# A change to a kernel

A Trainium2 kernel in Tile for eight cores. Each change is traced through the code before it is run; then its result is given, and at the end why.

## The inputs

From the reference program:

~~~python
kernel_name = 'mk_decoder_postln_d1_seqx_r8_1d619e'
~~~

The reference program's inputs, by name, type and shape, before any split over the cores:

~~~text
x: bfloat16 [4, 256, 128]
ctx_1024: bfloat16 [4, 256, 128]
L0_attn_w_qkv: bfloat16 [128, 384]
L0_attn_b_qkv: bfloat16 [384]
L0_attn_w_out: bfloat16 [128, 128]
L0_attn_b_out: bfloat16 [128]
L0_xattn_Wq: bfloat16 [128, 128]
L0_xattn_bq: bfloat16 [128]
L0_xattn_Wk: bfloat16 [128, 128]
L0_xattn_bk: bfloat16 [128]
L0_xattn_Wv: bfloat16 [128, 128]
L0_xattn_bv: bfloat16 [128]
L0_xattn_Wo: bfloat16 [128, 128]
L0_xattn_bo: bfloat16 [128]
L0_ffn_router_w: bfloat16 [16, 128]
L0_ffn_gate_up_w: bfloat16 [16, 128, 256]
L0_ffn_down_w: bfloat16 [16, 128, 128]
L0_ffn_shared_gate_w: bfloat16 [256, 128]
L0_ffn_shared_up_w: bfloat16 [256, 128]
L0_ffn_shared_down_w: bfloat16 [128, 256]
~~~

## The kernel

This version passes the check below.

~~~python
import ml_dtypes
import numpy as np
import concourse.bass as bass
from concourse import mybir
AF = mybir.ActivationFunctionType
ALU = mybir.AluOpType
AX = mybir.AxisListType
dt = mybir.dt
F32, F16, BF16 = dt.float32, dt.float16, dt.bfloat16
SHIFT = 6.5
NEG = -30000.0
R8 = 8 ** -0.5
DEN_LO, DEN_HI = 2e-3, 6e4
PMAX = 0x7B80
def input_shard_spec():
    return {
        "x": (("core_a", "core_b"), None, None),
        "ctx_1024": (("core_a", "core_b"), None, None),
    }
def _tables():
    p = np.arange(128)
    eye = np.eye(128)
    perm = np.zeros((128, 128))
    perm[p ^ 4, p] = 1.0
    k, q = np.arange(64)[:, None], np.arange(64)[None, :]
    nb = np.zeros((128, 2, 64))
    nb[:64, 0] = np.where(k <= q, 0.0, NEG)
    nb[:64, 1] = np.where(q <= k, 0.0, NEG)
    ii = np.zeros((128, 128))
    ii[:64] = np.concatenate([np.eye(64), np.eye(64)], 1)
    hm = (p[:, None] // 8 % 4 == np.arange(4)[None, :]).astype(np.float32)
    inv = 1.0 / 10000.0 ** (2.0 * (p % 4).astype(np.float32) / 8.0)
    ang = inv[:, None] * np.arange(256, dtype=np.float32)[None, :]
    cos, sin = np.cos(ang), np.sin(ang) * np.where(p % 8 < 4, -1.0, 1.0)[:, None]
    f = lambda *a: np.concatenate(a, 1).astype(np.float16)
    b = lambda *a: np.concatenate(a, 1).astype(ml_dtypes.bfloat16).view(np.float16)
    ch = np.concatenate([hm.view(np.float16), f(hm)], 1)
    return ch, np.concatenate([f(eye, nb.reshape(128, 128), ii), b(perm)], 1), f(cos, sin)
def kernel(tc, ins, outs):
    nc = tc.nc
    out = outs[0][:, :, :]
    ins = {k: v[tuple(slice(None) for _ in v.shape)] for k, v in ins.items()}
    with tc.sbuf_pool(name="sb", bufs=1) as sb, tc.psum_pool(name="ps", bufs=1) as ps:
        every = sb.tile([128, 1024], BF16, name="every")
        with tc.manual_schedule():
            body = _Body(tc, nc, ins, sb, ps, every)
            mine = body.run()
        with tc.If(body.flag < 4096):
            body.safe()
        with tc.collective(replica_groups=[list(range(8))], shared_outs=[every[:]], sems=1) as cc:
            (recv,) = cc.sems
            cc.remote_dma_broadcast_einops(every[:], mine[:], remote_sem=recv, repeat="R (a b) f -> S (R a) (b f)", sizes={"b": 8})
            cc.wait_inc(recv, 16, acquire=[every[:]])
        nc.sync.dma_start(out=out.rearrange("b s f -> (b s f)").rearrange("(p k) -> p k", p=128), in_=every[:])
class _Body:
    def __init__(self, tc, nc, ins, sb, ps, every):
        self.tc, self.nc, self.ins, self.sb, self.ps, self.every = tc, nc, ins, sb, ps, every
        self.sfx = ""
    def T(self, shape, dtype, name):
        return self.sb.tile(shape, dtype, name=name + self.sfx)
    def M(self, shape=(128, 512), dtype=F32):
        return self.ps.tile(list(shape), dtype, name="m", tag="m", bufs=2)
    def D(self, shape=(128, 2, 512), dtype=F32):
        return self.ps.tile(list(shape), dtype, name="D", tag="D", bufs=3)
    def warm(self, ap, n):
        for _ in range(n):
            w = ap.shape[-1]
            rhs = self.wz[:].unsqueeze(1).broadcast_to([128, w // 128, 128])
            self.nc.tensor.matmul(ap.rearrange("p (a b) -> p a b", b=128), lhsT=self.wz[:], rhs=rhs, start=True, stop=True)
    def clamp(self, p):
        p = p.bitcast(dt.int16)
        self.nc.vector.tensor_scalar(out=p, in0=p, scalar1=PMAX, scalar2=None, op0=ALU.min)
    def attn_out(self, po, rc, pt, between=lambda: None):
        DVE, PE = self.nc.vector, self.nc.tensor
        DVE.reciprocal(out=rc, in_=po[:, :, 8])
        on = self.T([128, 16, 8], F16, "on")
        DVE.tensor_tensor(out=on[:], in0=po[:, :, 0:8], in1=rc.unsqueeze(2).broadcast_to([128, 16, 8]), op=ALU.mult)
        between()
        PE.transpose(pt[:], on[:].rearrange("p h d -> p (h d)"), self.id16)
        oT = self.T([128, 128], F16, "oT")
        DVE.tensor_copy(out=oT[:], in_=pt[:])
        return oT
    def rstd(self, py):
        ACT, PE = self.nc.scalar, self.nc.tensor
        sq = self.T([128, 128], F16, "sq")
        ACT.activation(sq[:], py[:, 0], AF.Square, scale=128 ** -0.5)
        PE.matmul(py[:, 1], lhsT=self.onesm[:], rhs=sq[:], start=True, stop=True)
        lr = self.T([128, 2, 128], F32, "lr")
        ACT.activation(lr[:, 0], py[:, 1], AF.Ln, bias=1e-5)
        ACT.activation(lr[:, 1], lr[:, 0], AF.Exp, scale=-0.5)
        return lr[:, 1]
    def run(self):
        nc, ins, T, M, D = self.nc, self.ins, self.T, self.M, self.D
        PE, ACT, DVE, POOL, SP = nc.tensor, nc.scalar, nc.vector, nc.gpsimd, nc.sync
        chnp, c1np, c2np = _tables()
        chd = nc.inline_tensor(chnp, name="tab_ch")
        c1d = nc.inline_tensor(c1np, name="tab_c1")
        c2d = nc.inline_tensor(c2np, name="tab_c2")
        xo = T([128, 2, 128], BF16, "xo")
        ch = T([128, 12], F16, "ch")
        c1 = T([128, 512], F16, "c1")
        wqkv = T([128, 384], BF16, "wqkv")
        bqkv = T([128, 384], BF16, "bqkv")
        ctx = T([128, 2, 128], BF16, "ctx")
        wx = T([128, 4, 128], BF16, "wx")
        c2 = self.c2 = T([128, 2, 256], F16, "c2")
        wout = T([128, 128], BF16, "wout")
        bx = T([128, 5, 128], BF16, "bx")
        rw = T([16, 128], BF16, "rw")
        sgu = T([128, 2, 2, 128], BF16, "sgu")
        sd = T([128, 2, 128], BF16, "sd")
        gu = self.gu = T([128, 16, 256], BF16, "gu")
        dw = self.dw = T([128, 16, 128], BF16, "dw")
        def row(k):
            return ins[k].rearrange("(o e) -> o e", o=1)
        own = self.own = T([128, 128], F16, "own")
        DVE.memset(own[:], 0.0)
        DVE.memset(bqkv[:], 0.0)
        SP.dma_start(out=xo[:], in_=ins["x"][0].rearrange("(p t) d -> p t d", t=2))
        ACT.dma_start(out=wqkv[:], in_=ins["L0_attn_w_qkv"])
        SP.dma_start(out=bqkv[0:1, :], in_=row("L0_attn_b_qkv"))
        SP.dma_start(out=ch[:], in_=chd[:])
        SP.dma_start(out=ctx[:], in_=ins["ctx_1024"][0].rearrange("(t p) d -> p t d", p=128))
        SP.dma_start(out=c1[:], in_=c1d[:])
        SP.dma_start(out=wx[:, 0, :], in_=ins["L0_xattn_Wk"])
        SP.dma_start(out=c2[:].rearrange("p a b -> p (a b)"), in_=c2d[:])
        SP.dma_start(out=wout[:], in_=ins["L0_attn_w_out"])
        SP.dma_start(out=wx[:, 2, :], in_=ins["L0_xattn_Wq"])
        SP.dma_start(out=wx[:, 1, :], in_=ins["L0_xattn_Wv"])
        SP.dma_start(out=wx[:, 3, :], in_=ins["L0_xattn_Wo"])
        SP.dma_start(out=sgu[:, 0], in_=ins["L0_ffn_shared_gate_w"].rearrange("(t p) d -> p t d", p=128))
        SP.dma_start(out=sgu[:, 1], in_=ins["L0_ffn_shared_up_w"].rearrange("(t p) d -> p t d", p=128))
        SP.dma_start(out=sd[:], in_=ins["L0_ffn_shared_down_w"].rearrange("c (t s) -> c t s", t=2))
        SP.dma_start(out=rw[:], in_=ins["L0_ffn_router_w"])
        for a, b in ((0, 6), (6, 11), (11, 16)):
            SP.dma_start(out=gu[:, a:b], in_=ins["L0_ffn_gate_up_w"][a:b].rearrange("e d h -> d e h"))
        for g in range(4):
            SP.dma_start(out=dw[:, 4 * g:4 * g + 4], in_=ins["L0_ffn_down_w"][4 * g:4 * g + 4].rearrange("e h c -> h e c"))
        hmf = ch[:, 0:8].bitcast(F32)
        hm = ch[:, 8:12]
        id16 = self.id16 = c1[:, 0:128]
        ii = self.ii = c1[0:64, 256:384]
        pm = c1[:, 384:512].bitcast(BF16)
        ACT.preload_act_table_set("natural_log_exp_and_others")
        wz = self.wz = T([128, 128], BF16, "wz")
        DVE.memset(wz[:], 0.0)
        ones = self.ones = T([128, 256], BF16, "ones")
        DVE.memset(ones[:], 1.0)
        DVE.memset(bx[:], 0.0)
        bp = T([128, 2, 16, 2, 4], BF16, "bp")
        DVE.memset(bp[:], 0.0)
        half = self.half = DVE.snap(DVE.partition_id() % 2)
        v9 = self.v9 = T([128, 16, 9], F16, "v9")
        vn = self.vn = T([128, 4, 2, 2, 9], F16, "vn")
        pN = self.pN = T([128, 4, 2, 128], F16, "pN")
        cv9 = self.cv9 = T([128, 2, 16, 9], F16, "cv9")
        DVE.memset(v9[:], 1.0)
        DVE.memset(vn[:], 0.0)
        for c in range(2):
            DVE.memset(vn[64 * c:64 * c + 64, :, :, c, 8], 1.0)
        onesm = self.onesm = T([128, 128], F16, "onesm")
        DVE.memset(onesm[:], 1.0)
        floor = self.floor = T([128, 16, 9], BF16, "floor")
        DVE.memset(floor[:], 0.0)
        DVE.memset(floor[:, :, 8], 1e-30)
        ib = self.ib = T([128, 128], BF16, "ib")
        POOL.memset(ib[:], 1.0)
        POOL.affine_select(out=own[0:64], in_=own[0:64], compare_op=ALU.is_ge, fill=NEG, base=64, pattern=[[-1, 128]], channel_multiplier=1)
        POOL.affine_select(out=own[64:128], in_=own[64:128], compare_op=ALU.is_ge, fill=NEG, base=0, pattern=[[1, 128]], channel_multiplier=-1)
        POOL.affine_select(out=ib[:], in_=ib[:], compare_op=ALU.is_equal, fill=0.0, base=0, pattern=[[-1, 128]], channel_multiplier=1)
        rows = ["L0_xattn_bk", "L0_attn_b_out", "L0_xattn_bq", "L0_xattn_bv", "L0_xattn_bo"]
        for n in (0, 2, 1, 4):
            POOL.dma_start(out=bx[0:1, n, :], in_=row(rows[n]))
        POOL.memset(pN[:], 0.0)
        poff = POOL.snap(POOL.partition_id() % 2 * 64)
        nbm = self.nbm = T([64, 64], F16, "nbm")
        POOL.tensor_copy(out=nbm[:], in_=c1[0:64, bass.ds(poff + 128, 64)])
        for n, b in enumerate((0, 2)):
            b4 = bx[0:1, b, :].rearrange("p (h a d) -> p h a d", h=16, a=2)
            POOL.tensor_copy(out=bp[0:1, n, :, 0, :], in_=b4[:, :, 1, :])
            POOL.tensor_copy(out=bp[0:1, n, :, 1, :], in_=b4[:, :, 0, :])
        POOL.dma_start(out=bx[0:1, 3, :], in_=row(rows[3]))
        POOL.memset(cv9[:], 1.0)
        bkp = bp[:, 0].rearrange("p h a d -> p (h a d)")
        bqp = bp[:, 1].rearrange("p h a d -> p (h a d)")
        rec = self.rec = T([128, 32], F32, "rec")
        aoff = self.aoff = ACT.snap(64 - ACT.partition_id() % 2 * 64)
        pkk = D((128, 512))
        sO = [D(), D()]
        def own_mask(j, n):
            PE.matmul(sO[j // 2][:, j % 2, 256 * n:256 * n + 256].rearrange("p (i q) -> p i q", i=2), lhsT=ib[:],
                      rhs=own[:].unsqueeze(1).broadcast_to([128, 2, 128]), start=(n == 0), stop=False)
        self.warm(pkk[:, 0:512], 1)
        self.warm(pkk[:, 0:256], 1)
        for m in range(4):
            own_mask(m // 2, m % 2)
        pxt = M((128, 256), BF16)
        for t in range(2):
            PE.transpose(pxt[:, 128 * t:128 * t + 128], xo[:, t, :], ib[:])
        for m in range(4, 6):
            own_mask(m // 2, m % 2)
        pq = M((128, 128))
        PE.matmul(pq[:], lhsT=bqkv[:, 0:128], rhs=ones[:, 0:128], start=True, stop=False)
        xT = self.xT = T([128, 256], BF16, "xT")
        tok = pxt[:].rearrange("p (t q) -> p q t", t=2)
        DVE.tensor_copy(out=xT[:, 0:128].rearrange("p (q t) -> p q t", t=2), in_=tok[:, bass.ds(half * 64, 64)])
        DVE.tensor_copy(out=xT[:, 128:256].rearrange("p (a q t) -> p a q t", a=2, t=2),
                        in_=tok[:, bass.ds(64 - half * 32, 32)].unsqueeze(1).broadcast_to([128, 2, 32, 2]))
        PE.matmul(pq[:], lhsT=wqkv[:, 0:128], rhs=xT[:, 0:128], start=False, stop=True)
        PE.matmul(pkk[:, 0:192], lhsT=bqkv[:, 128:256], rhs=ones[:, 0:192], start=True, stop=False)
        PE.matmul(pkk[:, 0:128], lhsT=wqkv[:, 128:256], rhs=xT[:, 0:128], start=False, stop=False)
        PE.matmul(pkk[:, 128:192], lhsT=wqkv[:, 128:256], rhs=xT[:, 128:192], start=False, stop=True)
        for m in range(6, 8):
            own_mask(m // 2, m % 2)
        qbd = self.qbd = T([128, 4, 128], F16, "qbd")
        kT = self.kT = T([128, 192], F16, "kT")
        qbn = self.qbn = T([128, 4, 64], F16, "qbn")
        for n in range(2):
            DVE.tensor_tensor(out=qbd[:, 2 * n:2 * n + 2], in0=pq[:].unsqueeze(1).broadcast_to([128, 2, 128]),
                              in1=hm[:, 2 * n:2 * n + 2].unsqueeze(2).broadcast_to([128, 2, 128]), op=ALU.mult)
        DVE.tensor_copy(out=qbn[:], in_=qbd[:, :, bass.ds(64 - half * 64, 64)])
        ACT.activation(kT[:], pkk[:, 0:192], AF.Copy)
        pv2 = M((128, 512))
        pv = pv2[:, 0:256].rearrange("p (a b) -> p a b", a=2)
        for n in range(2):
            for j in range(4):
                r = slice(32 * j, 32 * j + 32)
                PE.matmul(sO[j // 2][:, j % 2, 256 * n:256 * n + 256].rearrange("p (i q) -> p i q", i=2), lhsT=kT[r, 0:128],
                          rhs=qbd[r, 2 * n:2 * n + 2], start=False, stop=(n == 1))
        pO = T([128, 4, 4, 128], F16, "pO")
        sN = [D(), None]
        def nb_scores(t):
            for u in range(2):
                PE.matmul(sN[t][:, u, 0:128].rearrange("p (i q) -> p i q", i=2), lhsT=ii,
                          rhs=nbm[:].unsqueeze(1).broadcast_to([64, 2, 64]), start=True, stop=False)
            for c in range(2):
                for u in range(2):
                    j = 2 * t + u
                    r = slice(32 * j, 32 * j + 32)
                    PE.matmul(sN[t][64 * c:64 * c + 64, u, 0:128].rearrange("p (i q) -> p i q", i=2), lhsT=kT[r, 128:192],
                              rhs=qbn[r, 2 * c:2 * c + 2, :], start=False, stop=True)
        for t, ns in ((0, (0, 1)), (0, (2, 3)), (1, (0, 3))):
            i = slice(ns[0], ns[1] + 1)
            ACT.activation(pO[:, 2 * t:2 * t + 2, i], sO[t][:].rearrange("p j (i q) -> p j i q", i=4)[:, :, i], AF.Exp, scale=R8, bias=-SHIFT)
        pcw = M((128, 4, 128), BF16)
        for t in range(2):
            PE.transpose(pcw[:, t, :], ctx[:, t, :], ib[:])
        for n in range(2):
            PE.transpose(pcw[:, 2 + n, :], wx[:, 0, :], (ib[:], pm)[n])
        for n in range(2):
            PE.matmul(pv[:, n, :], lhsT=xT[:, 128 * n:128 * n + 128], rhs=wqkv[:, 256:384], start=(n == 0), stop=False)
        for n in range(2):
            PE.matmul(pv[:, n, :], lhsT=ones[:, 0:128], rhs=bqkv[:, 256:384], start=False, stop=False)
        pcol = pv2[:, 256:260]
        for n, r in enumerate((bx[:, 1, :], bx[:, 4, :], bx[:, 2, :], bqp)):
            PE.matmul(pcol[:, n:n + 1], lhsT=r, rhs=ones[:, 0:1], start=False, stop=(n == 3))
        nb_scores(0)
        cm = self.cm = T([128, 128], F16, "cm")
        DVE.tensor_scalar(out=cm[:], in0=id16, scalar1=1.0 / 128, scalar2=None, op0=ALU.subtract)
        cw = self.cw = T([128, 8, 128], BF16, "cw")
        DVE.tensor_copy(out=cw[:, 0:4], in_=pcw[:])
        DVE.tensor_copy(out=v9[:, :, 0:8], in_=pv[:, 0].rearrange("p (h d) -> p h d", d=8))
        for c in range(2):
            DVE.tensor_copy(out=vn[64 * c:64 * c + 64, :, :, c, 0:8],
                            in_=pv[64 * c:64 * c + 64, 1].rearrange("p (j c i d) -> p j c i d", j=4, c=2, i=2)[:, :, c])
        bcol = self.bcol = T([128, 4], F32, "bcol")
        DVE.tensor_copy(out=bcol[:], in_=pcol)
        self.clamp(pO[:, 0:2])
        sN[1] = D()
        cT = cw[:, 0:2].rearrange("p a b -> p (a b)")
        pk = M((128, 2, 256))
        PE.matmul(pk[:, 0, :], lhsT=bx[:, 0, :], rhs=ones[:], start=True, stop=False)
        PE.matmul(pk[:, 1, :], lhsT=bkp, rhs=ones[:], start=False, stop=False)
        PE.matmul(pk[:, 0, :], lhsT=cw[:, 2, :], rhs=cT, start=False, stop=False)
        PE.matmul(pk[:, 1, :], lhsT=cw[:, 3, :], rhs=cT, start=False, stop=True)
        nb_scores(1)
        kcs = T([128, 2, 256], F16, "kcs")
        DVE.tensor_tensor(out=kcs[:, 0], in0=pk[:, 0], in1=c2[:, 0], op=ALU.mult)
        self.clamp(pO[:, 2:4])
        kbd = self.kbd = T([128, 4, 256], F16, "kbd")
        bcl = self.bcl = T([128, 2], BF16, "bcl")
        POOL.tensor_copy(out=bcl[:], in_=bcol[:, 0:2])
        qb0 = T([128, 128], F16, "qb0")
        qb = self.qb = T([128, 128], F16, "qb")
        POOL.tensor_scalar(out=qb0[:], in0=c2[:, 0, bass.ds(poff * 2, 128)], scalar1=bcol[:, 2:3], scalar2=None, op0=ALU.mult)
        POOL.tensor_scalar(out=qb[:], in0=c2[:, 1, bass.ds(poff * 2, 128)], scalar1=bcol[:, 3:4], scalar2=None, op0=ALU.mult)
        pcw2 = D((128, 4, 128), BF16)
        for n in range(2):
            PE.transpose(pcw2[:, 1 + n, :], wx[:, 2, :], (ib[:], pm)[n])
        PE.transpose(pcw2[:, 0, :], wx[:, 1, :], ib[:])
        PE.transpose(pcw2[:, 3, :], wout[:], ib[:])
        po = M((128, 16, 9))
        self.pv_own(po, pO, 0)
        near = pN[:].rearrange("p j i q -> p (j i) q")
        for t in range(2):
            ACT.activation(pN[:, 2 * t:2 * t + 2, :, bass.ds(aoff, 64)], sN[t][:, :, 0:128].rearrange("p u (i q) -> p u i q", i=2), AF.Exp, scale=R8, bias=-SHIFT)
        self.pv_own(po, pO, 1)
        for t in range(2):
            self.clamp(near[:, 4 * t:4 * t + 4, bass.ds(64 - half * 64, 64)])
        DVE.tensor_tensor(out=kcs[:, 1], in0=pk[:, 1], in1=c2[:, 1], op=ALU.mult)
        kr = T([128, 256], F16, "kr")
        POOL.tensor_tensor(out=kr[:], in0=kcs[:, 0, :], in1=kcs[:, 1, :], op=ALU.add)
        POOL.tensor_tensor(out=qb[:], in0=qb0[:], in1=qb[:], op=ALU.add)
        self.pv_nb(po)
        ACT.activation(cw[:, 4:8], pcw2[:], AF.Copy)
        s2 = {(0, 0): D(), (0, 1): D()}
        def x_pre(c, ts):
            for i in range(4):
                for j in [2 * t + u for t in ts for u in range(2)]:
                    r = slice(32 * j, 32 * j + 32)
                    PE.matmul(s2[c, j // 2][:, j % 2, 128 * i:128 * i + 128], lhsT=kbd[r, i, 128 * c:128 * c + 128], rhs=qb[r, :],
                              start=(i == 0), stop=False)
        def x_scores(c, ts):
            for i in range(4):
                for j in [2 * t + u for t in ts for u in range(2)]:
                    r = slice(32 * j, 32 * j + 32)
                    PE.matmul(s2[c, j // 2][:, j % 2, 128 * i:128 * i + 128], lhsT=kbd[r, i, 128 * c:128 * c + 128], rhs=q1[r, :],
                              start=False, stop=(i == 3))
        abT = T([128, 5, 128], F16, "abT")
        woc = self.woc = abT[:, 2]
        pab = s2[0, 1]
        PE.matmul(pab[:, 0, 0:256].rearrange("p (a b) -> p a b", a=2), lhsT=cm[:], rhs=cw[:, 5:7], start=True, stop=True)
        PE.matmul(pab[:, 0, 256:384], lhsT=cw[:, 7], rhs=cm[:], start=True, stop=True)
        ACT.activation(abT[:, 0:3], pab[:, 0, 0:384].rearrange("p (a b) -> p a b", a=3), AF.Copy)
        wd = s2[0, 0][:, 0, :]
        pq2 = D((128, 2, 128))
        pya = M((128, 2, 128))
        pt = M((128, 128), F16)
        oT = self.attn_out(po, rec[:, 0:16], pt)
        PE.matmul(pab[:, 1, 0:256].rearrange("p (a b) -> p a b", a=2), lhsT=cw[:, 7], rhs=abT[:, 0:2], start=True, stop=True)
        ACT.activation(abT[:, 3:5], pab[:, 1, 0:256].rearrange("p (a b) -> p a b", a=2), AF.Copy)
        for n, rhs in enumerate((xT[:, 0:128], bcl[:, 0:1].broadcast_to([128, 128]))):
            PE.matmul(pya[:, 0], lhsT=cm[:], rhs=rhs, start=(n == 0), stop=False)
        PE.matmul(pya[:, 0], lhsT=woc, rhs=oT[:], start=False, stop=True)
        for n, rhs in enumerate((xT[:, 0:128], bcl[:, 0:1].broadcast_to([128, 128]))):
            for a in range(2):
                PE.matmul(pq2[:, a, :], lhsT=abT[:, a], rhs=rhs, start=(n == 0 and a == 0), stop=False)
        for a in range(2):
            PE.matmul(pq2[:, a, :], lhsT=abT[:, 3 + a], rhs=oT[:], start=False, stop=(a == 1))
        for i in range(4):
            DVE.tensor_scalar(out=kbd[:, i, :], in0=kr[:], scalar1=hmf[:, i:i + 1], scalar2=None, op0=ALU.mult)
        rs1 = self.rstd(pya)
        wm = M()
        x_pre(0, (0, 1))
        self.warm(wm[:], 2)
        qcs = T([128, 2, 128], F16, "qcs")
        DVE.tensor_tensor(out=qcs[:], in0=pq2[:], in1=c2[:, :, bass.ds(half * 128, 128)], op=ALU.mult)
        qr = T([128, 128], F16, "qr")
        DVE.tensor_tensor(out=qr[:], in0=qcs[:, 0], in1=qcs[:, 1], op=ALU.add)
        q1 = self.q1 = T([128, 128], F16, "q1")
        DVE.tensor_tensor(out=q1[:], in0=qr[:], in1=rs1, op=ALU.mult)
        x_scores(0, (0, 1))
        x1h = self.x1h = T([128, 128], F16, "x1h")
        x1f = T([128, 128], F32, "x1f")
        DVE.tensor_tensor(out=x1f[:], in0=pya[:, 0], in1=rs1, op=ALU.mult)
        DVE.tensor_copy(out=x1h[:], in_=x1f[:])
        x1l = self.x1l = T([128, 128], F16, "x1l")
        POOL.tensor_tensor(out=x1l[:], in0=x1f[:], in1=x1h[:], op=ALU.subtract)
        POOL.memset(self.every[0:1, 0:1], 0.0)
        pX = T([128, 2, 4, 4, 128], F16, "pX")
        def x_exp(c, t, n=1):
            for u in range(n):
                js = slice(2 * t + u, 2 * t + u + 3 - n)
                ACT.activation(pX[:, c, js].rearrange("p j i q -> p j (i q)"), s2[c, t][:, u:u + 3 - n], AF.Exp, scale=R8, bias=-SHIFT)
            for u in range(n):
                self.clamp(pX[:, c, 2 * t + u:2 * t + u + 3 - n])
        x_exp(0, 0)
        s2[1, 0] = D()
        x_pre(1, (0,))
        x_scores(1, (0,))
        pcv = M((128, 2, 128))
        for t in range(2):
            PE.matmul(pcv[:, t, :], lhsT=ones[:, 0:128], rhs=bx[:, 3, :], start=(t == 0), stop=False)
        for t in range(2):
            PE.matmul(pcv[:, t, :], lhsT=cw[:, t, :], rhs=cw[:, 4, :], start=False, stop=(t == 1))
        DVE.tensor_copy(out=cv9[:, :, :, 0:8], in_=pcv[:].rearrange("p t (h d) -> p t h d", d=8))
        pswA = M((128, 7, 128), BF16)
        for a in range(2):
            for t in range(2):
                PE.transpose(pswA[:, 2 * a + t, :], sgu[:, a, t, :], ib[:])
        for t in range(2):
            PE.transpose(pswA[:, 4 + t, :], sd[:, t, :], ib[:])
        PE.transpose(pswA[:, 6, 0:16], rw[:], ib[0:16, 0:16])
        x_exp(0, 1)
        s2[1, 1] = D()
        x_pre(1, (1,))
        x_scores(1, (1,))
        sw = self.sw = T([128, 6, 128], BF16, "sw")
        DVE.tensor_copy(out=sw[:], in_=pswA[:, 0:6, :])
        rwT = self.rwT = T([128, 16], F32, "rwT")
        DVE.tensor_copy(out=rwT[:], in_=pswA[:, 6, 0:16])
        po2 = M((128, 16, 9))
        self.pv_x(po2, pX, 0, 0)
        py2 = D((128, 2, 4, 128))
        wd = py2[:, 1].rearrange("p a b -> p (a b)")
        py2 = py2[:, 0]
        self.warm(wd, 3)
        pwo = M((128, 128))
        PE.matmul(pwo[:], lhsT=wx[:, 3, :], rhs=cm[:], start=True, stop=True)
        self.pv_x(po2, pX, 0, 1)
        x_exp(1, 0)
        wocT = self.wocT = T([128, 128], F16, "wocT")
        DVE.tensor_copy(out=wocT[:], in_=pwo[:])
        self.y2_pre(py2)
        self.warm(wd, 1)
        x_exp(1, 1, 2)
        wd = D()[:, 0, :]
        self.pv_x(po2, pX, 1, 0)
        self.pv_x(po2, pX, 1, 1, 0)
        self.warm(wd[:, 0:384], 1)
        self.pv_x(po2, pX, 1, 1, 1)
        pt = M((128, 128), F16)
        self.warm(wd, 3)
        oT2 = self.attn_out(po2, rec[:, 16:32], pt)
        self.warm(wd, 1)
        self.warm(wd[:, 0:256], 1)
        PE.matmul(py2[:, 0], lhsT=wocT[:], rhs=oT2[:], start=False, stop=True)
        self.warm(wd, 1)
        rs2 = self.rstd(py2)
        self.warm(wd, 3)
        ACT.preload_act_table_set("silu_and_others")
        self.flag_sum()
        return self.ffn(py2, rs2)
    def pv_own(self, po, pO, t):
        if t == 0:
            self.nc.tensor.matmul(po[:], lhsT=self.onesm[:], rhs=self.floor[:], start=True, stop=False)
        for h in range(8 * t, 8 * t + 8):
            self.nc.tensor.matmul(po[:, h, :], lhsT=pO[:, h // 4, h % 4, :], rhs=self.v9[:, h, :], start=False, stop=False)
    def pv_nb(self, po):
        for j in range(4):
            for i in range(2):
                self.nc.tensor.matmul(po[:, 4 * j + i:4 * j + i + 3:2, :], lhsT=self.pN[:, j, i, :], rhs=self.vn[:, j, i],
                                      start=False, stop=(j == 3 and i == 1))
    def pv_x(self, po, pX, c, t, half=None):
        if c == 0 and t == 0:
            self.nc.tensor.matmul(po[:], lhsT=self.onesm[:], rhs=self.floor[:], start=True, stop=False)
        hs = range(8 * t, 8 * t + 8) if half is None else range(8 * t + 4 * half, 8 * t + 4 * half + 4)
        for h in hs:
            self.nc.tensor.matmul(po[:, h, :], lhsT=pX[:, c, h // 4, h % 4, :], rhs=self.cv9[:, c, h, :], start=False, stop=(c == 1 and h == 15))
    def y2_pre(self, py2):
        PE = self.nc.tensor
        PE.matmul(py2[:, 0], lhsT=self.cm[:], rhs=self.x1h[:], start=True, stop=False)
        PE.matmul(py2[:, 0], lhsT=self.cm[:], rhs=self.x1l[:], start=False, stop=False)
        PE.matmul(py2[:, 0], lhsT=self.cm[:], rhs=self.bcl[:, 1:2].broadcast_to([128, 128]), start=False, stop=False)
    def neg_max_rows(self, mx, nm):
        nc, T, M = self.nc, self.T, self.M
        mb = T([128, 48], BF16, "mb" + nm)
        nc.vector.memset(mb[:], 0.0)
        nc.vector.tensor_scalar(out=mb[:, 0:16], in0=mx, scalar1=-1.0, scalar2=None, op0=ALU.mult)
        nc.vector.scalar_tensor_tensor(out=mb[:, 32:48], in0=mx, scalar=-1.0, in1=mb[:, 0:16], op0=ALU.mult, op1=ALU.subtract)
        pm = M((48, 128), BF16)
        nc.tensor.transpose(pm[:], mb[:], self.ib[:])
        row = T([128, 128], BF16, "mrow" + nm)
        nc.vector.memset(row[:], 0.0)
        nc.vector.tensor_copy(out=row[0:48, :], in_=pm[:])
        return row
    def safe(self):
        nc, T, M, D = self.nc, self.T, self.M, self.D
        PE, ACT, DVE, POOL = nc.tensor, nc.scalar, nc.vector, nc.gpsimd
        self.sfx = "_s"
        ib, kT, qbd, qbn, kbd, cm, cw = self.ib, self.kT, self.qbd, self.qbn, self.kbd, self.cm, self.cw
        rows = [slice(32 * j, 32 * j + 32) for j in range(4)]
        mo = T([128, 16], F32, "mo")
        mn = T([128, 16], F32, "mn")
        near = bass.ds(64 - self.half * 64, 64)
        nbf = T([64, 128], F16, "nbf")
        DVE.memset(nbf[:], NEG)
        DVE.tensor_copy(out=nbf[:, near], in_=self.nbm[:])
        pick = T([128, 16], BF16, "pick")
        DVE.tensor_tensor(out=pick[:], in0=ib[:, 0:16], in1=ib[:, 32:48], op=ALU.add)
        for j, r in enumerate(rows):
            s = M((128, 4, 128))
            PE.matmul(s[:], lhsT=self.own[:], rhs=ib[:].unsqueeze(1).broadcast_to([128, 4, 128]), start=True, stop=False)
            for i in range(4):
                PE.matmul(s[:, i, :], lhsT=qbd[r, i, :], rhs=kT[r, 0:128], start=False, stop=(i == 3))
            DVE.tensor_reduce(out=mo[:, 4 * j:4 * j + 4], in_=s[:], axis=AX.X, op=ALU.max)
            s = M((128, 4, 64))
            PE.matmul(s[:], lhsT=nbf[:], rhs=self.ii[:, 0:64].unsqueeze(1).broadcast_to([64, 4, 64]), start=True, stop=False)
            for i in range(4):
                PE.matmul(s[:, i, :], lhsT=qbd[r, i, :], rhs=kT[r, 128:192], start=False, stop=(i == 3))
            DVE.tensor_reduce(out=mn[:, 4 * j:4 * j + 4], in_=s[:], axis=AX.X, op=ALU.max)
        DVE.tensor_tensor(out=mo[:], in0=mo[:], in1=mn[:], op=ALU.max)
        ro = self.neg_max_rows(mo[:], "o")
        rn = T([128, 64], BF16, "rn")
        DVE.tensor_copy(out=rn[:], in_=ro[:, near])
        pickn = T([128, 4, 2, 2, 64], BF16, "pickn")
        for j in range(4):
            for i in range(2):
                DVE.tensor_copy(out=pickn[:, j, i], in_=pick[:, 4 * j + i:4 * j + i + 3:2].unsqueeze(2).broadcast_to([128, 2, 64]))
        pO = T([128, 4, 4, 128], F16, "pO")
        po = M((128, 16, 9))
        for t in range(2):
            s = D()
            for u in range(2):
                j = 2 * t + u
                PE.matmul(s[:, u, :].rearrange("p (i q) -> p i q", i=4), lhsT=ib[:],
                          rhs=self.own[:].unsqueeze(1).broadcast_to([128, 4, 128]), start=True, stop=False)
                for i in range(4):
                    h = 4 * j + i
                    PE.matmul(s[:, u, 128 * i:128 * i + 128], lhsT=pick[:, h:h + 1].broadcast_to([128, 128]), rhs=ro[:], start=False, stop=False)
                PE.matmul(s[:, u, :].rearrange("p (i q) -> p i q", i=4), lhsT=kT[rows[j], 0:128], rhs=qbd[rows[j]], start=False, stop=True)
            ACT.activation(pO[:, 2 * t:2 * t + 2].rearrange("p j i q -> p j (i q)"), s[:], AF.Exp, scale=R8)
            s = D()
            for u in range(2):
                j = 2 * t + u
                PE.matmul(s[:, u, 0:128].rearrange("p (i q) -> p i q", i=2), lhsT=self.ii,
                          rhs=self.nbm[:].unsqueeze(1).broadcast_to([64, 2, 64]), start=True, stop=False)
                for i in range(2):
                    PE.matmul(s[:, u, 64 * i:64 * i + 64], lhsT=pickn[:, j, i].rearrange("p a b -> p (a b)"), rhs=rn[:],
                              start=False, stop=False)
                for c in range(2):
                    PE.matmul(s[64 * c:64 * c + 64, u, 0:128].rearrange("p (i q) -> p i q", i=2), lhsT=kT[rows[j], 128:192],
                              rhs=qbn[rows[j], 2 * c:2 * c + 2, :], start=False, stop=True)
            ACT.activation(self.pN[:, 2 * t:2 * t + 2, :, bass.ds(self.aoff, 64)],
                           s[:, :, 0:128].rearrange("p u (i q) -> p u i q", i=2), AF.Exp, scale=R8)
        self.pv_own(po, pO, 0)
        self.pv_own(po, pO, 1)
        self.pv_nb(po)
        rec = T([128, 32], F32, "rec")
        pt = M((128, 128), F16)
        oT = self.attn_out(po, rec[:, 0:16], pt)
        py = D((128, 4, 128))
        PE.matmul(py[:, 0], lhsT=cm[:], rhs=self.xT[:, 0:128], start=True, stop=False)
        PE.matmul(py[:, 0], lhsT=cm[:], rhs=self.bcl[:, 0:1].broadcast_to([128, 128]), start=False, stop=False)
        PE.matmul(py[:, 0], lhsT=self.woc, rhs=oT[:], start=False, stop=True)
        rs1 = self.rstd(py)
        x1f = T([128, 128], F32, "x1f")
        x1h = T([128, 128], F16, "x1h")
        x1l = T([128, 128], F16, "x1l")
        DVE.tensor_tensor(out=x1f[:], in0=py[:, 0], in1=rs1, op=ALU.mult)
        DVE.tensor_copy(out=x1h[:], in_=x1f[:])
        DVE.tensor_tensor(out=x1l[:], in0=x1f[:], in1=x1h[:], op=ALU.subtract)
        self.x1h, self.x1l = x1h, x1l
        pq2 = M((128, 2, 128))
        for n in range(2):
            PE.matmul(pq2[:, n, :], lhsT=cw[:, 5 + n, :], rhs=x1h[:], start=(n == 0), stop=(n == 1))
        qcs = T([128, 2, 128], F16, "qcs")
        q1 = T([128, 128], F16, "q1")
        DVE.tensor_tensor(out=qcs[:], in0=pq2[:], in1=self.c2[:, :, bass.ds(self.half * 128, 128)], op=ALU.mult)
        DVE.tensor_tensor(out=q1[:], in0=qcs[:, 0], in1=qcs[:, 1], op=ALU.add)
        mx = T([128, 16], F32, "mx")
        for j, r in enumerate(rows):
            for g in range(2):
                s = M((128, 2, 256))
                for i in range(2):
                    PE.matmul(s[:, i, :], lhsT=self.qb[r, :], rhs=kbd[r, 2 * g + i, :], start=(i == 0), stop=False)
                for i in range(2):
                    PE.matmul(s[:, i, :], lhsT=q1[r, :], rhs=kbd[r, 2 * g + i, :], start=False, stop=(i == 1))
                DVE.tensor_reduce(out=mx[:, 4 * j + 2 * g:4 * j + 2 * g + 2], in_=s[:], axis=AX.X, op=ALU.max)
        rx = self.neg_max_rows(mx[:], "x")
        pX = T([128, 2, 4, 4, 128], F16, "pX")
        for c in range(2):
            for t in range(2):
                s = D()
                for u in range(2):
                    j = 2 * t + u
                    r = rows[j]
                    for i in range(4):
                        h = 4 * j + i
                        PE.matmul(s[:, u, 128 * i:128 * i + 128], lhsT=pick[:, h:h + 1].broadcast_to([128, 128]), rhs=rx[:],
                                  start=(i == 0), stop=False)
                    for i in range(4):
                        for q in (self.qb, q1):
                            PE.matmul(s[:, u, 128 * i:128 * i + 128], lhsT=kbd[r, i, 128 * c:128 * c + 128], rhs=q[r, :],
                                      start=False, stop=(i == 3 and q is q1))
                ACT.activation(pX[:, c, 2 * t:2 * t + 2].rearrange("p j i q -> p j (i q)"), s[:], AF.Exp, scale=R8)
        po2 = M((128, 16, 9))
        for c in range(2):
            for t in range(2):
                self.pv_x(po2, pX, c, t)
        pt = M((128, 128), F16)
        oT2 = self.attn_out(po2, rec[:, 16:32], pt)
        py2 = D((128, 4, 128))
        self.y2_pre(py2)
        PE.matmul(py2[:, 0], lhsT=self.wocT[:], rhs=oT2[:], start=False, stop=True)
        rs2 = self.rstd(py2)
        self.ffn(py2, rs2, safe=True)
    def flag_sum(self):
        POOL, T = self.nc.gpsimd, self.T
        g1, self.g2 = T([128, 32], F16, "g1"), T([128, 32], F16, "g2")
        POOL.tensor_scalar(out=g1[:], in0=self.rec[:], scalar1=1 / DEN_HI, scalar2=None, op0=ALU.is_ge)
        POOL.tensor_scalar(out=self.g2[:], in0=self.rec[:], scalar1=1 / DEN_LO, scalar2=None, op0=ALU.is_le)
        POOL.tensor_tensor(out=self.g2[:], in0=self.g2[:], in1=g1[:], op=ALU.mult)
    def ffn(self, py2, rs2, safe=False):
        nc, T, M, D = self.nc, self.T, self.M, self.D
        PE, ACT, DVE, POOL = nc.tensor, nc.scalar, nc.vector, nc.gpsimd
        gu, dw, sw, id16 = self.gu, self.dw, self.sw, self.id16
        x2h = T([128, 128], F16, "x2h")
        x2f = T([128, 128], F32, "x2f")
        DVE.tensor_tensor(out=x2h[:], in0=py2[:, 0], in1=rs2, op=ALU.mult)
        DVE.tensor_tensor(out=x2f[:], in0=py2[:, 0], in1=rs2, op=ALU.mult)
        G, s_t, hh, us = {}, {}, {}, {}
        nn = lambda g: 4 if g < 4 else 2
        def gate_up(g):
            if g not in G:
                G[g] = D((128, 2, 4, 128)) if g < 4 else M((128, 2, 2, 128))
            n = nn(g)
            for a in range(2):
                for e in range(n):
                    w = gu[:, 4 * g + e, 128 * a:128 * a + 128] if g < 4 else sw[:, 2 * a + e, :]
                    PE.matmul(G[g][:, a, e, :], lhsT=w, rhs=x2h[:],
                              start=(e == 0 and (a == 0 or g < 4)), stop=(e == n - 1 and (a == 1 or g < 4)))
        def silu(g):
            s_t[g] = T([128, 4, 128], BF16, f"s{g}")
            ACT.activation(s_t[g][:, 0:nn(g)], G[g][:, 0, 0:nn(g)], AF.Silu)
        def copy_up(g):
            us[g] = T([128, 4, 128], BF16, f"u{g}")
            ACT.activation(us[g][:], G[g][:, 1], AF.Copy)
        def mul_up(g):
            hh[g] = T([128, 4, 128], BF16, f"hh{g}")
            u = us[g][:] if g in us else G[g][:, 1, 0:nn(g)]
            DVE.tensor_tensor(out=hh[g][:, 0:nn(g)], in0=u, in1=s_t[g][:, 0:nn(g)], op=ALU.mult)
        def mul_w(g, parts=1):
            h2 = T([128, 4, 128], BF16, f"h2{g}")
            for p in range(parts):
                es = slice(4 * p // parts, 4 * (p + 1) // parts)
                DVE.tensor_tensor(out=h2[:, es], in0=pW[g // 2][:, g % 2 * 4 + es.start:g % 2 * 4 + es.stop, :], in1=hh[g][:, es], op=ALU.mult)
            hh[g] = h2
        def down(g):
            for e in range(nn(g)):
                PE.matmul(pyf[:], lhsT=hh[g][:, e, :], rhs=dw[:, 4 * g + e, :] if g < 4 else sw[:, 4 + e, :], start=False, stop=(g == 3 and e == 3))
        pW = {}
        def w_rows(n):
            pW[n] = (M, D)[n]((128, 8, 128), F16)
            for e in range(8):
                PE.transpose(pW[n][:, e, :], wf[:, 8 * n + e:8 * n + e + 1].broadcast_to([128, 128]), id16)
        gate_up(4)
        plg = M((128, 48))
        PE.matmul(plg[:, 0:16], lhsT=x2f[:], rhs=self.rwT[:], start=True, stop=safe)
        if not safe:
            PE.matmul(plg[:, 16:48], lhsT=self.onesm[:], rhs=self.g2[:], start=False, stop=True)
        gate_up(0)
        gate_up(1)
        silu(4)
        m8 = T([128, 8], F32, "m8")
        DVE.max(out=m8[:], in_=plg[:, 0:16])
        DVE.memset(m8[:, 2:8], 3e38)
        if not safe:
            fi = T([1, 1], dt.int32, "fi")
            with nc.allow_low_precision("a count of at most 4096"):
                DVE.tensor_reduce(out=fi[:], in_=plg[0:1, 16:48], axis=AX.X, op=ALU.add)
        lgr = T([128, 16], F32, "lgr")
        DVE.match_replace(out=lgr[:], in_to_replace=m8[:], in_values=plg[:, 0:16], imm_value=-3e38)
        sg = T([128, 16], F32, "sg")
        ACT.activation(sg[:], plg[:, 0:16], AF.Tanh, scale=0.5)
        mk = T([128, 16], F32, "mk")
        DVE.tensor_scalar(out=mk[:], in0=lgr[:], scalar1=-3e38, scalar2=0.5, op0=ALU.is_equal, op1=ALU.mult)
        silu(0)
        silu(1)
        gate_up(2)
        mul_up(4)
        wf = T([128, 16], F16, "wf")
        DVE.scalar_tensor_tensor(out=wf[:], in0=sg[:], scalar=1.0, in1=mk[:], op0=ALU.add, op1=ALU.mult)
        mul_up(0)
        silu(2)
        w_rows(0)
        copy_up(2)
        pyf = M((128, 128))
        gate_up(3)
        PE.matmul(pyf[:], lhsT=x2h[:], rhs=id16, start=True, stop=False)
        down(4)
        mul_up(1)
        w_rows(1)
        mul_w(0)
        mul_up(2)
        silu(3)
        copy_up(3)
        ACT.preload_act_table_set("natural_log_exp_and_others")
        down(0)
        mul_w(1)
        mul_w(2)
        down(1)
        mul_up(3)
        down(2)
        mul_w(3, 2)
        down(3)
        st3 = T([128, 6], F32, "st3")
        mv3 = T([128, 2], F32, "mv3")
        lr3 = T([128, 2], F32, "lr3")
        yc = T([128, 128], F32, "yc")
        DVE.bn_stats(out=st3[:], in_=pyf[:])
        DVE.bn_aggr(out=mv3[:], in_=st3[:])
        ACT.activation(lr3[:, 0:1], mv3[:, 1:2], AF.Ln, bias=1e-5)
        ACT.activation(lr3[:, 1:2], lr3[:, 0:1], AF.Exp, scale=-0.5)
        DVE.tensor_scalar(out=yc[:], in0=pyf[:], scalar1=mv3[:, 0:1], scalar2=None, op0=ALU.subtract)
        if not safe:
            self.flag = nc.values_load(fi[0:1, 0:1], min_val=0, max_val=4096)
            self.mine = T([128, 128], BF16, "mine")
        DVE.tensor_scalar(out=self.mine[:], in0=yc[:], scalar1=lr3[:, 1:2], scalar2=None, op0=ALU.mult)
        return self.mine
~~~

## The check

Each version is built for the chip and then run in the instruction-level simulator with its race detector on. The run must end, and the outputs must be finite and agree with the reference within bounds. A version can fail by a data race, a semaphore race, a deadlock, NaN or inf, wrong values, a read of memory that it has not written, or a refusal by the build. The simulator fills memory that was never written with NaN and refuses most reads of bytes that still belong to an earlier tile. Tile gives a tile its slot at its first write; tiles of one tag take their slots in the order in which the code first writes them, while other ready work may be reordered; a deadlock over slots is found when the kernel is built. The race detector takes semaphore waits and drains, with what follows from them, as order. Queue order serves between TensorE's matmuls and transposes, except in the row-tile case below; on another engine it does not order a compute instruction's write after an earlier compute instruction's read, whatever the distance. It also counts as data races, when nothing orders them, two engines on one PSUM bank and 32-partition quadrant, reads included; two matmuls from different row tiles of one tiling mode into one bank and quadrant; and two Pool instructions in which different Q7 cores both read or both write the same 16 partitions, the cores being counted from each operand's start partition. A wait on an engine's compute instruction covers its earlier compute instructions. Most reads of SBUF or PSUM bytes last written under another tensor's name are refused, padding included.

## Change 1, to the kernel above

~~~diff
--- before.py
+++ after.py
@@ -152,7 +152,7 @@
         half = self.half = DVE.snap(DVE.partition_id() % 2)
         v9 = self.v9 = T([128, 16, 9], F16, "v9")
         vn = self.vn = T([128, 4, 2, 2, 9], F16, "vn")
-        pN = self.pN = T([128, 4, 2, 128], F16, "pN")
+        pN = self.pN = T([128, 2, 2, 2, 128], F16, "pN")
         cv9 = self.cv9 = T([128, 2, 16, 9], F16, "cv9")
         DVE.memset(v9[:], 1.0)
         DVE.memset(vn[:], 0.0)
@@ -228,20 +228,20 @@
                 PE.matmul(sO[j // 2][:, j % 2, 256 * n:256 * n + 256].rearrange("p (i q) -> p i q", i=2), lhsT=kT[r, 0:128],
                           rhs=qbd[r, 2 * n:2 * n + 2], start=False, stop=(n == 1))
         pO = T([128, 4, 4, 128], F16, "pO")
-        sN = [D(), None]
-        def nb_scores(t):
+        sN = D((128, 2, 4, 128))
+        def nb_scores():
             for u in range(2):
-                PE.matmul(sN[t][:, u, 0:128].rearrange("p (i q) -> p i q", i=2), lhsT=ii,
-                          rhs=nbm[:].unsqueeze(1).broadcast_to([64, 2, 64]), start=True, stop=False)
-            for c in range(2):
-                for u in range(2):
-                    j = 2 * t + u
-                    r = slice(32 * j, 32 * j + 32)
-                    PE.matmul(sN[t][64 * c:64 * c + 64, u, 0:128].rearrange("p (i q) -> p i q", i=2), lhsT=kT[r, 128:192],
-                              rhs=qbn[r, 2 * c:2 * c + 2, :], start=False, stop=True)
-        for t, ns in ((0, (0, 1)), (0, (2, 3)), (1, (0, 3))):
-            i = slice(ns[0], ns[1] + 1)
-            ACT.activation(pO[:, 2 * t:2 * t + 2, i], sO[t][:].rearrange("p j (i q) -> p j i q", i=4)[:, :, i], AF.Exp, scale=R8, bias=-SHIFT)
+                PE.matmul(sN[:, u, 0:2].rearrange("p t (i q) -> p (t i) q", i=2), lhsT=ii,
+                          rhs=nbm[:].unsqueeze(1).broadcast_to([64, 4, 64]), start=True, stop=False)
+            for t in range(2):
+                for c in range(2):
+                    for u in range(2):
+                        j = 2 * t + u
+                        r = slice(32 * j, 32 * j + 32)
+                        PE.matmul(sN[64 * c:64 * c + 64, u, t].rearrange("p (i q) -> p i q", i=2), lhsT=kT[r, 128:192],
+                                  rhs=qbn[r, 2 * c:2 * c + 2, :], start=False, stop=(t == 1))
+        for t in range(2):
+            ACT.activation(pO[:, 2 * t:2 * t + 2].rearrange("p j i q -> p j (i q)"), sO[t][:], AF.Exp, scale=R8, bias=-SHIFT)
         pcw = M((128, 4, 128), BF16)
         for t in range(2):
             PE.transpose(pcw[:, t, :], ctx[:, t, :], ib[:])
@@ -254,7 +254,7 @@
         pcol = pv2[:, 256:260]
         for n, r in enumerate((bx[:, 1, :], bx[:, 4, :], bx[:, 2, :], bqp)):
             PE.matmul(pcol[:, n:n + 1], lhsT=r, rhs=ones[:, 0:1], start=False, stop=(n == 3))
-        nb_scores(0)
+        nb_scores()
         cm = self.cm = T([128, 128], F16, "cm")
         DVE.tensor_scalar(out=cm[:], in0=id16, scalar1=1.0 / 128, scalar2=None, op0=ALU.subtract)
         cw = self.cw = T([128, 8, 128], BF16, "cw")
@@ -266,14 +266,12 @@
         bcol = self.bcol = T([128, 4], F32, "bcol")
         DVE.tensor_copy(out=bcol[:], in_=pcol)
         self.clamp(pO[:, 0:2])
-        sN[1] = D()
         cT = cw[:, 0:2].rearrange("p a b -> p (a b)")
         pk = M((128, 2, 256))
         PE.matmul(pk[:, 0, :], lhsT=bx[:, 0, :], rhs=ones[:], start=True, stop=False)
         PE.matmul(pk[:, 1, :], lhsT=bkp, rhs=ones[:], start=False, stop=False)
         PE.matmul(pk[:, 0, :], lhsT=cw[:, 2, :], rhs=cT, start=False, stop=False)
         PE.matmul(pk[:, 1, :], lhsT=cw[:, 3, :], rhs=cT, start=False, stop=True)
-        nb_scores(1)
         kcs = T([128, 2, 256], F16, "kcs")
         DVE.tensor_tensor(out=kcs[:, 0], in0=pk[:, 0], in1=c2[:, 0], op=ALU.mult)
         self.clamp(pO[:, 2:4])
@@ -291,12 +289,11 @@
         PE.transpose(pcw2[:, 3, :], wout[:], ib[:])
         po = M((128, 16, 9))
         self.pv_own(po, pO, 0)
-        near = pN[:].rearrange("p j i q -> p (j i) q")
-        for t in range(2):
-            ACT.activation(pN[:, 2 * t:2 * t + 2, :, bass.ds(aoff, 64)], sN[t][:, :, 0:128].rearrange("p u (i q) -> p u i q", i=2), AF.Exp, scale=R8, bias=-SHIFT)
+        near = pN[:].rearrange("p u t i q -> p (u t i) q")
+        ACT.activation(pN[:].rearrange("p u t i q -> p u (t i) q")[:, :, :, bass.ds(aoff, 64)],
+                       sN[:, :, 0:2].rearrange("p u t (i q) -> p u (t i) q", i=2), AF.Exp, scale=R8, bias=-SHIFT)
         self.pv_own(po, pO, 1)
-        for t in range(2):
-            self.clamp(near[:, 4 * t:4 * t + 4, bass.ds(64 - half * 64, 64)])
+        self.clamp(near[:, :, bass.ds(64 - half * 64, 64)])
         DVE.tensor_tensor(out=kcs[:, 1], in0=pk[:, 1], in1=c2[:, 1], op=ALU.mult)
         kr = T([128, 256], F16, "kr")
         POOL.tensor_tensor(out=kr[:], in0=kcs[:, 0, :], in1=kcs[:, 1, :], op=ALU.add)
@@ -429,7 +426,7 @@
     def pv_nb(self, po):
         for j in range(4):
             for i in range(2):
-                self.nc.tensor.matmul(po[:, 4 * j + i:4 * j + i + 3:2, :], lhsT=self.pN[:, j, i, :], rhs=self.vn[:, j, i],
+                self.nc.tensor.matmul(po[:, 4 * j + i:4 * j + i + 3:2, :], lhsT=self.pN[:, j % 2, j // 2, i, :], rhs=self.vn[:, j, i],
                                       start=False, stop=(j == 3 and i == 1))
     def pv_x(self, po, pX, c, t, half=None):
         if c == 0 and t == 0:
@@ -511,7 +508,7 @@
                 for c in range(2):
                     PE.matmul(s[64 * c:64 * c + 64, u, 0:128].rearrange("p (i q) -> p i q", i=2), lhsT=kT[rows[j], 128:192],
                               rhs=qbn[rows[j], 2 * c:2 * c + 2, :], start=False, stop=True)
-            ACT.activation(self.pN[:, 2 * t:2 * t + 2, :, bass.ds(self.aoff, 64)],
+            ACT.activation(self.pN[:, :, t, :, bass.ds(self.aoff, 64)],
                            s[:, :, 0:128].rearrange("p u (i q) -> p u i q", i=2), AF.Exp, scale=R8)
         self.pv_own(po, pO, 0)
         self.pv_own(po, pO, 1)
~~~

### Trace

1. Hunks in order.
 - pN goes from [128,4,2,128] to [128,2,2,2,128], now indexed (u, t, i, q). It keeps 1024 fp16 per partition.
 - sN goes from two D tiles to one D((128,2,4,128)), tag "D", bufs=3. nb_scores loses its argument, writes one mask matmul per u over t=0,1, then eight 32-row matmuls. The three pO exps become two.
 - `nb_scores(0)` becomes `nb_scores()`.
 - `sN[1] = D()` and `nb_scores(1)` are removed.
 - Two pN exps become one, and two near clamps become one.
 - pv_nb reads `pN[:, j % 2, j // 2, i, :]`.
 - safe() writes `pN[:, :, t, :, ds]`.

2. pO exps. For t=0 and t=1, `pO[:, 2*t:2*t+2].rearrange("p j i q -> p j (i q)")` is [128,2,512], and `sO[t][:]` is [128,2,512]. Together they cover j=0..3 and all i, the same area as before. The clamps `pO[:, 0:2]` and `pO[:, 2:4]` follow as RAW dependences that Tile tracks.

3. Geometry of sN. A D slot is 2 x 512 fp32, two banks. In sN [128,2,4,128], u selects the bank (4*128*4 = 2048 bytes), and t occupies columns 128t..128t+127 of that bank. So sN[:,0] is bank b and sN[:,1] is bank b+1, with columns 0:256 used in each. Before the change, sN[t][:,u] gave four different banks, one for each j=2t+u.

4. Mask matmul. `sN[:, u, 0:2].rearrange("p t (i q) -> p (t i) q", i=2)` is [128,4,64]; steps 128 (t) and 64 (i) merge. The rhs `nbm[:].unsqueeze(1).broadcast_to([64, 4, 64])` has 256 columns, and lhsT `ii` is [64,128]. With start=True it clears bank u's bits on all four quadrants and sets columns 0:256. Both u masks are issued before any accumulating matmul, and no later start=True touches these banks. Does t=1 lose its mask? No: its columns 128:256 have bits set and are added to. The values are right if order holds.

5. Accumulating matmuls, by hand. Order: t, then c, then u.
 - t=0,c=0,u=0: j=0, rows 0:32, out partitions 0:64, bank b, columns 0:128.
 - t=0,c=0,u=1: j=1, rows 32:64, partitions 0:64, bank b+1.
 - t=0,c=1,u=0: j=0, rows 0:32, partitions 64:128, bank b.
 - t=0,c=1,u=1: j=1, rows 32:64, partitions 64:128, bank b+1.
 - t=1,c=0,u=0: j=2, rows 64:96, partitions 0:64, bank b, columns 128:256.
 - t=1,c=0,u=1: j=3, rows 96:128, partitions 0:64, bank b+1.
 - t=1,c=1,u=0: j=2, rows 64:96, partitions 64:128, bank b.
 - t=1,c=1,u=1: j=3, rows 96:128, partitions 64:128, bank b+1.

6. Do two row tiles of one mode meet in one bank and quadrant? The first and fifth have K=32 and M=64, so the same tiling mode; row tiles 0 and 64; same column tile (partitions 0:64), same bank b, quadrants 0 and 1. Disjoint columns do not help: the Trainium skill's PSUM page says two TensorE writes from different row tiles of one tiling mode into one bank and quadrant raise the collision, and that software must synchronise them. The same holds for j=1 against j=3 in bank b+1, and for c=1 in quadrants 2 and 3.

7. Is there an order between them? Both are in nb_scores with no other engine's instruction on sN in between. The check lets queue order serve between TensorE instructions except across row tiles. The three matmuls between the first and fifth use rows 0:32 and 32:64 only; none is a full-array matmul, and none waits on a completion of the first. The fifth's operands kT and qbn were already needed by the first, so no new semaphore wait arises there. Nothing closes the pair.

8. Could the earlier kernel have had such a pair? In x_pre and x_scores the bank is `s2[c, j // 2][:, j % 2]`, one for each j; in the own scores `sO[j // 2][:, j % 2]`, again one for each j; old nb_scores used `sN[t][.., u, ..]`, one for each j. In safe(), s[:, u] holds one j within each tile, and reuse of M passes through DVE's reduce. The full 128-row own_mask and the 64-row mask are of other tiling modes than the 32-row matmuls. So the passing kernel keeps one bank per row tile, and the merge is what puts j and j+2 together.

9. D slots. First writes: pkk slot 0, sO0 slot 1, sO1 slot 2, sN slot 0 (after the kT copy and the end of pkk), pcw2 slot 1 (after exp t=0), pab slot 2 (after exp t=1), pq2 slot 0 (after the pN exp), s2[0,0] slot 1 (after the cw[:,4:8] copy). Each release comes from an instruction issued earlier in program order and not dependent on the newcomer. There is no cycle.

10. pN exp. Output: pN as "p u (t i) q" with `bass.ds(aoff, 64)` gives [128,2,4,64]; input `sN[:, :, 0:2]` as "p u (t i) q" gives [128,2,4,64]. Index (u,t,i) agrees on both sides. ScalarE reads both banks of one tile; Tile makes it wait for the last matmuls. The clamp on `near[:, :, ds]` is [128,8,64] and covers the same elements.

11. pv_nb. j=0..3 read (u,t) = (0,0),(1,0),(0,1),(1,1), which matches j=2t+u, and vn[:, j, i] is unchanged. The zeros come from `POOL.memset(pN[:], 0.0)`, still whole.

12. safe(). For t, `self.pN[:, :, t, :, ds]` is [128,2,2,64] over u, i, q; the input is [128,2,2,64]. Consistent. PSUM there is not merged.

13. Weighing. Shapes, flags, slots and values close. What does not close is row tiles 0/64 and 32/96 writing one bank and quadrant with nothing ordering them; it is present in any schedule, since it lies in straight-line TensorE code. The forecast is that the race detector stops the version in nb_scores, at the t=1 matmuls, as a PSUM data race.

Verdict before the run: it fails with a data race (chance of passing: 5 in 100).

### Result

The version failed with a data race.

~~~text
concourse.bass_interp.WorkerRaceCondition: Worker process crashed during simulation: 1 (exit code 1), 2 (exit code 1), 3 (exit code 1), 4 (exit code 1), 5 (exit code 1), 6 (exit code 1), 7 (exit code 1), 8 (exit code 1)
Worker 1 raised bass_rust.PsumBankConflict: PSUM bank conflict (core 0): PE WRITE(D_236) and the earlier PE WRITE(D_236) both use PSUM bank 0, partitions 0-31, and nothing orders them: the earlier instruction is PE instruction #80 and engine PE is only synchronized with PE instructions through #30. PSUM collision: two Tensor Engine matmuls from different row tiles (stationary operands at SBUF partitions 0 and 64, tiling mode 32x64) write the same PSUM bank quadrant (partitions 0-63 and 0-63) without ordering. The PE array runs different row tiles of one tiling mode concurrently; on trn2 this i [cut]
Prior Instruction I-254 :  PE Matmult wait:S[DVE_88]>=18 out=[dt.float32@D_236_set:[[1024, 64], [1, 128]]] in=[dt.float16@qbn_221_set:[[256, 32], [1, 128]], dt.float16@kT_220_set+128:[[192, 32], [1, 64]]] start_tensor_calc=False stop_tensor_calc=False tile_size=(32, 64) tile_position=(0, 0) ldweights=False  layer=timed_kernel
Current Instruction I-258 :  PE Matmult out=[dt.float32@D_236_set+128:[[1024, 64], [1, 128]]] in=[dt.float16@qbn_221_set+16384:[[256, 32], [1, 128]], dt.float16@kT_220_set+12416:[[192, 32], [1, 64]]] start_tensor_calc=False stop_tensor_calc=True tile_size=(32, 64) tile_position=(64, 0) ldweights=False  layer=timed_kernel
Prior Instruction Traceback:
File "kernel.py", line 47, in kernel
mine = body.run()
File "kernel.py", line 257, in run
nb_scores()
File "kernel.py", line 241, in nb_scores
PE.matmul(sN[64 * c:64 * c + 64, u, t].rearrange("p (i q) -> p i q", i=2), lhsT=kT[r, 128:192],
~~~

## Trying a fix

Steps 6 and 7 found it: I-254 (PE #80, row tile 0) and I-258 (row tile 64), mode 32x64, share bank 0, partitions 0-63; PE is synchronized only through #30. The t=1 matmuls need a completion wait covering t=0, since two banks cannot separate four row tiles.

~~~diff
--- before.py
+++ after.py
@@ -230,17 +230,18 @@
         pO = T([128, 4, 4, 128], F16, "pO")
         sN = D((128, 2, 4, 128))
-        def nb_scores():
-            for u in range(2):
-                PE.matmul(sN[:, u, 0:2].rearrange("p t (i q) -> p (t i) q", i=2), lhsT=ii,
-                          rhs=nbm[:].unsqueeze(1).broadcast_to([64, 4, 64]), start=True, stop=False)
-            for t in range(2):
-                for c in range(2):
-                    for u in range(2):
-                        j = 2 * t + u
-                        r = slice(32 * j, 32 * j + 32)
-                        PE.matmul(sN[64 * c:64 * c + 64, u, t].rearrange("p (i q) -> p i q", i=2), lhsT=kT[r, 128:192],
-                                  rhs=qbn[r, 2 * c:2 * c + 2, :], start=False, stop=(t == 1))
+        def nb_scores(t):
+            if t == 0:
+                for u in range(2):
+                    PE.matmul(sN[:, u, 0:2].rearrange("p t (i q) -> p (t i) q", i=2), lhsT=ii,
+                              rhs=nbm[:].unsqueeze(1).broadcast_to([64, 4, 64]), start=True, stop=False)
+            for c in range(2):
+                for u in range(2):
+                    j = 2 * t + u
+                    r = slice(32 * j, 32 * j + 32)
+                    PE.matmul(sN[64 * c:64 * c + 64, u, t].rearrange("p (i q) -> p i q", i=2), lhsT=kT[r, 128:192],
+                              rhs=qbn[r, 2 * c:2 * c + 2, :], start=False, stop=(t == 1))
         for t in range(2):
             ACT.activation(pO[:, 2 * t:2 * t + 2].rearrange("p j i q -> p j (i q)"), sO[t][:], AF.Exp, scale=R8, bias=-SHIFT)
+        nb_scores(0)
         pcw = M((128, 4, 128), BF16)
         for t in range(2):
@@ -255,5 +256,4 @@
         for n, r in enumerate((bx[:, 1, :], bx[:, 4, :], bx[:, 2, :], bqp)):
             PE.matmul(pcol[:, n:n + 1], lhsT=r, rhs=ones[:, 0:1], start=False, stop=(n == 3))
-        nb_scores()
         cm = self.cm = T([128, 128], F16, "cm")
         DVE.tensor_scalar(out=cm[:], in0=id16, scalar1=1.0 / 128, scalar2=None, op0=ALU.subtract)
@@ -273,4 +273,5 @@
         PE.matmul(pk[:, 0, :], lhsT=cw[:, 2, :], rhs=cT, start=False, stop=False)
         PE.matmul(pk[:, 1, :], lhsT=cw[:, 3, :], rhs=cT, start=False, stop=True)
+        nb_scores(1)
         kcs = T([128, 2, 256], F16, "kcs")
         DVE.tensor_tensor(out=kcs[:, 0], in0=pk[:, 0], in1=c2[:, 0], op=ALU.mult)
~~~

With t=0 issued before the `pcw` transposes, the VectorE copy of `pcw` into `cw` waits for TensorE past t=0; the `pk` matmuls wait for that copy, and t=1 follows them. Masks, columns and the single exp stay. The open accumulation in `sN` now spans other work, but no later start=True touches its banks. The earlier first write of `sN` needs only the `kT` copy and `nbm`, so no slot cycle appears; a fault hidden so far remains the main risk. Chance of passing: 86 in 100.

The patched version passed the check.

The run confirms that the build, the race detector and the value comparison accept the patched version, which was not run on a chip. The patch cures the fault with waits already there and keeps the merge. It gives up the single `nb_scores()` call, and the `pcw` transposes now queue behind t=0. "needs only the `kT` copy and `nbm`" omits `ii`, read from `c1`, but `nbm` is copied from `c1` too, so no further load is waited for. No other printed place needs mending. Neither move was tested alone.

## Why change 1 failed

The rule that decides is in the check and on the Trainium skill's PSUM page: queue order does not separate different row tiles of one tiling mode that write one bank and quadrant, and disjoint columns do not help. Before the change each j had its own bank, so no order was needed. A chip can be harmed: the page measures such pairs as error 1004 at four or more fp32 columns per matmul, and these write 128. Not run on a chip.

The trace in hindsight. The trace reached the reported cause in steps 5 to 7, and the message confirms it. The failing version was built and reached the simulator, which bears out step 9's finding of no slot cycle. The failing run did not check the pN indexing of steps 10 and 11; the patched version keeps one `sN` tile, its single exp and the single clamp, and passed with compared values. That supports those steps, though with `sN` first written earlier than they assumed. The run does not show whether the `safe()` arm of step 12 was executed. Only one core's pair is printed in full; the j=1 against j=3 pair is likely the same, not named.

To carry over. When PSUM tiles are merged so that several matmuls of fewer than 128 rows share a bank, list each matmul's stationary start partition, bank and output quadrants. Two different row tiles of one mode in one bank and quadrant need an order beyond the TensorE queue, even at disjoint columns. A wait through another engine that covers the first matmul can supply it.
